# A change to a kernel

A Trainium2 kernel in raw Bass for eight cores. Each change is traced through the code before it is run; then its result is given, and at the end why.

## The inputs

From the reference program:

~~~python
kernel_name = 'mk_audio_tower_d2_tok_audfeat512_r4_4fab04'
~~~

The reference program's inputs, by name, type and shape, before any split over the cores:

~~~text
x: float32 [4, 750, 128]
L0_tok_W_z: float32 [128, 128, 2]
L0_tok_b_z: float32 [128]
L0_tok_W_f: float32 [128, 128, 2]
L0_tok_b_f: float32 [128]
L0_tok_W_o: float32 [128, 128, 2]
L0_tok_b_o: float32 [128]
L0_attn_Wqk: float32 [128, 256]
L0_attn_bqk: float32 [256]
L0_attn_Wv: float32 [128, 128]
L0_attn_bv: float32 [128]
L0_attn_Wo: float32 [128, 128]
L0_attn_bo: float32 [128]
L0_attn_rotations: float32 [8, 4, 16]
L0_ffn_router_w: float32 [128, 4]
L0_ffn_router_b: float32 [4]
L0_ffn_enc_w1: float32 [4, 128, 256]
L0_ffn_enc_b1: float32 [4, 256]
L0_ffn_enc_w2: float32 [4, 256, 256]
L0_ffn_enc_b2: float32 [4, 256]
L0_ffn_enc_g: float32 [4, 256]
L0_ffn_enc_beta: float32 [4, 256]
L0_ffn_attn_in_w: float32 [4, 256, 768]
L0_ffn_attn_in_b: float32 [4, 768]
L0_ffn_attn_out_w: float32 [4, 256, 256]
L0_ffn_attn_out_b: float32 [4, 256]
L0_ffn_lstm_wi_f: float32 [4, 256, 1024]
L0_ffn_lstm_wh_f: float32 [4, 256, 1024]
L0_ffn_lstm_b_f: float32 [4, 1024]
L0_ffn_lstm_wi_b: float32 [4, 256, 1024]
L0_ffn_lstm_wh_b: float32 [4, 256, 1024]
L0_ffn_lstm_b_b: float32 [4, 1024]
L0_ffn_sig_w1: float32 [4, 512, 256]
L0_ffn_sig_b1: float32 [4, 256]
L0_ffn_sig_w2: float32 [4, 256, 256]
L0_ffn_sig_b2: float32 [4, 256]
L0_ffn_tan_w1: float32 [4, 512, 256]
L0_ffn_tan_b1: float32 [4, 256]
L0_ffn_tan_w2: float32 [4, 256, 256]
L0_ffn_tan_b2: float32 [4, 256]
L0_ffn_dec_w1: float32 [4, 256, 256]
L0_ffn_dec_b1: float32 [4, 256]
L0_ffn_dec_w2: float32 [4, 256, 128]
L0_ffn_dec_b2: float32 [4, 128]
L0_ffn_dec_g: float32 [4, 128]
L0_ffn_dec_beta: float32 [4, 128]
L1_attn_W_Q: float32 [128, 128]
L1_attn_W_K: float32 [128, 128]
L1_attn_W_V: float32 [128, 128]
L1_ffn_pos_w: float32 [128, 1, 3]
L1_ffn_pos_b: float32 [128]
L1_ffn_qkv_w: float32 [384, 128]
L1_ffn_qkv_b: float32 [384]
L1_ffn_wo_w: float32 [128, 128]
L1_ffn_wo_b: float32 [128]
~~~

## The kernel

This version passes the check below. Parts that the changes do not touch are left out, as marked.

~~~python
from contextlib import ExitStack
import concourse.bass as bass
from concourse import mybir
ALU = mybir.AluOpType
ACT = mybir.ActivationFunctionType
F32 = mybir.dt.float32
F16 = mybir.dt.float16
BF16 = mybir.dt.bfloat16
AX = mybir.AxisListType.X
P = 128
B, T, E = 1, 749, 4
D_EXPERT = 2 * P
BANK = 512
# ... lines 14 to 17 left out
TH = -(-T // 2)
# ... lines 19 to 21 left out
QUAD = 4
# ... lines 23 to 35 left out
S = 107
GATE_COLS = 8
G_GATE, O_GATE = 4, 6
PIECES = ((0, 7), (7, S))
CHUNKS = ((0, TH), (TH, T))
CW = TH
XW = -(-TH // 2)
# ... lines 43 to 49 left out
def end_stage(nc, sems):
    nc.clear_and_free_semaphores(sems)
    nc.all_engine_barrier()
def stage_tok(nc, x, w_tok, b_tok, h_out):
    with ExitStack() as ctx:
        sems = []
        ctx.callback(end_stage, nc, sems)
        sb = lambda n, shape, dt=F32: ctx.enter_context(nc.sbuf_tensor(f"tok_{n}", shape, dt))
        def sem(n):
            sems.append(nc.alloc_semaphore(f"tok_{n}"))
            return sems[-1]
# ... lines 61 to 75 left out
        block = ctx.enter_context(nc.Block())
        @block.sync
        def _(sp):
            sp.dma_start(w_sb[:], w_tok).then_inc(w_loaded, 16)
            sp.dma_start(b_sb[:], b_tok).then_inc(w_loaded, 16)
            for b in range(B):
                sp.dma_start(x_sb[:, b], x[:, b]).then_inc(x_loaded[b], 16)
            for b in range(B):
                sp.wait_ge(step, 4 * b + 4)
                sp.dma_start(h_out[:, b], h_sb[:, b % 2]).then_inc(stored[b % 2], 16)
            sp.wait_ge(stored[0], 16)
        @block.tensor
        def _(pe):
            pe.wait_ge(w_loaded, 32)
            for b in range(B):
                pe.wait_ge(x_loaded[b], 16)
                for g in range(3):
                    if b:
                        pe.wait_ge(gate_out, 3 * (b - 1) + g + 1)
                    for lo, hi in COLS_OF:
                        for tap in range(2):
                            mm = nc.tensor.matmul(g_ps[g][:, lo:hi], w_sb[:, g, tap], x_sb[:, b, lo + tap:hi + tap],
                                                  start=(tap == 0), stop=(tap == 1))
                    mm.then_inc(gate_mm, 1)
        @block.scalar
        def _(act):
            for b in range(B):
                for g in range(3):
                    act.wait_ge(gate_mm, 3 * b + g + 1)
                    if b >= 2 and g == 0:
                        act.wait_ge(step, 4 * (b - 2) + 4)
                    nc.scalar.activation(gate[:, b % 2, g], g_ps[g][:, 0:T], ACT.Tanh if g == 0 else ACT.Sigmoid,
                                         bias=b_sb[:, g:g + 1]).then_inc(gate_out, 1)
        @block.vector
        def _(dve):
            for b in range(B):
                k = b % 2
                dve.wait_ge(gate_out, 3 * b + 3)
                nc.vector.tensor_tensor(fz[:, k], gate[:, k, 1], gate[:, k, 0], ALU.mult).then_inc(step, 1)
                dve.wait_ge(step, 4 * b + 1)
                nc.vector.tensor_tensor(inp[:, k], gate[:, k, 0], fz[:, k], ALU.subtract).then_inc(step, 1)
                dve.wait_ge(step, 4 * b + 2)
                nc.vector.tensor_tensor_scan(cell[:, k], gate[:, k, 1], inp[:, k], 0.0, ALU.mult, ALU.add).then_inc(step, 1)
                dve.wait_ge(step, 4 * b + 3)
                if b >= 2:
                    dve.wait_ge(stored[k], 16 * (b // 2))
                nc.vector.tensor_tensor(h_sb[:, k], gate[:, k, 2], cell[:, k], ALU.mult).then_inc(step, 1)
def stage_norm(nc, name, h_in, n_out, o_in=None, sum_in=None, w_o=None, cols=None, h_out=None, conv=False, pick=None,
               n_half=None, h_half=None):
    with ExitStack() as ctx:
        sems = []
        ctx.callback(end_stage, nc, sems)
        sb = lambda n, shape, dt=F32: ctx.enter_context(nc.sbuf_tensor(f"{name}_{n}", shape, dt))
        def sem(n):
            sems.append(nc.alloc_semaphore(f"{name}_{n}"))
            return sems[-1]
        norm = n_out is not None
        whole = conv or not norm
        pieces = ((0, h_in.shape[-1]),) if whole else ((0, TH), (T - TH, T))
# ... lines 135 to 147 left out
        o_sb = sb("o", [P, N, width])
# ... lines 149 to 161 left out
        h_done = sem("h_done")
# ... lines 163 to 176 left out
        block = ctx.enter_context(nc.Block())
# ... lines 178 to 246 left out
        def _(act):
            if norm:
                act.wait_ge(edge_done, 1)
            def square(b):
                act.wait_ge(d_done, b + 1)
                nc.scalar.activation(sq[:, b], d_sb[:, b], ACT.Square).then_inc(sq_done, 1)
            if norm:
                square(0)
            for b in range(N if norm else 0):
                if b + 1 < N:
                    square(b + 1)
                act.wait_ge(var_mm, b + 1)
                nc.scalar.activation(r_sb[:, b], v_ps[:, 0:width], ACT.Sqrt, bias=eps_sb[:]).then_inc(root_done, 1)
        @block.vector
        def _(dve):
# ... lines 262 to 286 left out
            for b in range(N):
# ... lines 288 to 297 left out
                done = n_done if conv else ready
# ... lines 299 to 317 left out
def stage_qkv(nc, name, src, w_qkv, cols, v_bias, q_parts, k_parts, v_aug, experts, heads, scale, q_src=None):
# ... lines 319 to 324 left out
    QK = 2 * MC
    with ExitStack() as ctx:
        sems = []
        ctx.callback(end_stage, nc, sems)
        sb = lambda n, shape, dt=F32: ctx.enter_context(nc.sbuf_tensor(f"{name}_{n}", shape, dt))
        def sem(n):
            sems.append(nc.alloc_semaphore(f"{name}_{n}"))
            return sems[-1]
# ... lines 333 to 339 left out
        part = sb("part", [P, QK, 3, T], BF16)
# ... lines 341 to 355 left out
        block = ctx.enter_context(nc.Block())
# ... lines 357 to 422 left out
        def _(act):
            for job in range(JOBS):
                for m in range(QK):
                    count = QK * job + m + 1
                    k = m % 2
                    act.wait_ge(whole_done, count + 1)
                    act.wait_ge(part_stored[m], job * 32 + 1)
                    nc.scalar.activation(part[:, m, 0, 0:width(m)], whole[:, k, 0:width(m)], ACT.Copy).then_inc(part_done[0], 1)
                    act.wait_ge(rest_done, count)
                    nc.scalar.activation(part[:, m, 1, 0:width(m)], rest[:, k, 0:width(m)], ACT.Copy).then_inc(part_done[1], 1)
        @block.vector
        def _(dve):
            nc.vector.memset(v_sb[:], 1.0).then_inc(ones_done, 1)
            dve.wait_ge(ones_done, 1)
            for job in range(JOBS):
# ... lines 438 to 444 left out
                for m in range(max(QK, NT)):
                    if m < QK:
                        k = m % 2
                        dve.wait_ge(qk_mm, QK * job + m + 1)
                        nc.vector.tensor_scalar(whole[:, k, 0:width(m)], qk_ps[k][:, 0:width(m)], col_sb[:, e, m:m + 1],
                                                scale if m < MC else 1.0, ALU.add, ALU.mult).then_inc(whole_done, 1)
# ... lines 451 to 460 left out
                    if m < QK:
                        dve.wait_ge(part_done[0], QK * job + m + 1)
                        nc.vector.tensor_tensor(rest[:, k, 0:width(m)], whole[:, k, 0:width(m)], part[:, m, 0, 0:width(m)], ALU.subtract).then_inc(rest_done, 1)
def stage_encode(nc, n_in, w1, w2, cols, e_out):
    D = D_EXPERT
    with ExitStack() as ctx:
        sems = []
        ctx.callback(end_stage, nc, sems)
        sb = lambda n, shape, dt=F32: ctx.enter_context(nc.sbuf_tensor(f"enc_{n}", shape, dt))
        def sem(n):
            sems.append(nc.alloc_semaphore(f"enc_{n}"))
            return sems[-1]
# ... lines 473 to 490 left out
        d_done, sq_done, y_done, h_done = sem("d_done"), sem("sq_done"), sem("y_done"), sem("h_done")
# ... lines 492 to 494 left out
        block = ctx.enter_context(nc.Block())
        @block.sync
        def _(sp):
            sp.dma_start(n_sb[:, 0], n_in[:, 0]).then_inc(n_loaded[0], 16)
            for e in range(E):
                sp.dma_start(w1_sb[:, e], w1[e]).then_inc(w_loaded[e], 16)
                sp.dma_start(w2_sb[:, e], w2[e].rearrange("(k p) n -> p k n", p=P)).then_inc(w_loaded[e], 16)
                sp.dma_start(col_sb[:, e], cols[e]).then_inc(w_loaded[e], 16)
            for b in range(1, B):
                sp.dma_start(n_sb[:, b], n_in[:, b]).then_inc(n_loaded[b], 16)
            for n in range(JOBS):
                sp.wait_ge(h_done, n * 2 + 2)
                sp.dma_start(e_out[n % E].rearrange("c p b t -> p c b t")[:, :, n // E:n // E + 1]
                             .rearrange("p c o t -> p c (o t)"), h_sb[:, n % 2]).then_inc(stored[n % 2], 16)
            for k in range(2):
                sp.wait_ge(stored[k], 16 * (JOBS // 2))
        @block.tensor
        def _(pe):
            pe.wait_ge(const_done, 1)
            def first(e):
# ... lines 515 to 546 left out
            first(0)
            second(0)
            first(1)
            for e in range(JOBS):
# ... lines 551 to 554 left out
                if e + 2 < JOBS:
                    first(e + 2)
        @block.scalar
        def _(act):
# ... lines 559 to 564 left out
            def scaled(e):
                for m in range(2):
                    act.wait_ge(y_done, e * 2 + m + 1)
                    act.wait_ge(stored[e % 2], 16 * (e // 2))
                    nc.scalar.activation(h_sb[:, e % 2, m], x_sb[:, e % 2, m], ACT.Identity, bias=col_sb[:, e % E, 6 + m:7 + m],
                                         scale=col_sb[:, e % E, 4 + m:5 + m]).then_inc(h_done, 1)
            def evacuate(e):
                for m in range(2):
                    act.wait_ge(x_mm, e * 2 + m + 1)
                    if e >= 2:
                        act.wait_ge(h_done, (e - 1) * 2)
# ... lines 576 to 596 left out
        def _(dve):
            nc.vector.memset(eps_sb[:], EPS)
            nc.vector.memset(avg[:], 1.0 / D).then_inc(const_done, 1)
            for e in range(JOBS):
                dve.wait_ge(mean_mm, e + 1)
                for m in range(2):
                    nc.vector.tensor_tensor(x_sb[:, e % 2, m], x_sb[:, e % 2, m], m_ps[:, 0:T], ALU.subtract
# ... lines 604 to 608 left out
                for m in range(2):
                    nc.vector.tensor_tensor(x_sb[:, e % 2, m], x_sb[:, e % 2, m], r_sb[:], ALU.mult).then_inc(y_done, 1)
def stage_lstm_inputs(nc, o_in, sum_in, w_o, w_i, cols, xw, wh, w_mv, half_scale, w_inv):
    D = D_EXPERT
    RAW = 4
    N = 2 * E
    with ExitStack() as ctx:
        sems = []
        ctx.callback(end_stage, nc, sems)
        sb = lambda n, shape, dt=F32: ctx.enter_context(nc.sbuf_tensor(f"xw_{n}", shape, dt))
        def sem(n):
            sems.append(nc.alloc_semaphore(f"xw_{n}"))
            return sems[-1]
        wo_sb = sb("wo", [P, E, 2, D])
        wi_sb = sb("wi", [P, E, 2, 2, 4 * D])
        col_sb = sb("cols", [P, E, 18])
        o_sb = sb("o", [P, 2, 2, XW])
        sum_sb = sb("sum", [P, 2, 2, XW])
        a_sb = sb("a", [P, 2, 2, XW])
        x_sb = sb("x", [P, 2, 2, XW, GATE_COLS])
        twice = sb("twice", [P, E, 18])
        raw = sb("raw", [P, RAW, 2 * 4 * D])
        peak = sb("peak", [P, 2 * E])
        most = sb("most", [P, 2 * E])
        scale = sb("scale", [P, 2 * E])
# ... lines 634 to 642 left out
        raw_loaded = [sem(f"raw_loaded{k}") for k in range(RAW)]
        peak_done, most_done, scale_step, scaled, hi_done, lo_done = (
            sem(n) for n in ("peak_done", "most_done", "scale_step", "scaled", "hi_done", "lo_done"))
        SCALE_STEPS = 5
        stored = [sem(f"stored{k}") for k in range(2)]
        start_from_one(nc, (a_out, stored, x_out,))
        block = ctx.enter_context(nc.Block())
        trips = len(XW_CHUNKS)
# ... lines 651 to 658 stand in the diff
                    lo, hi = XW_CHUNKS[i]
                    sp.dma_start(dst[:, e % 2, c, 0:hi - lo], src[e, 0].rearrange("(c p) t -> c p t", p=P)[c][:, lo:hi]
                                 ).then_inc(o_loaded[e % 2], 16)
        @block.sync
        def _(sp):
# ... lines 664 to 672 left out
            def trip(i, last):
                for e in range(E):
# ... lines 675 to 680 left out
                    for d in range(2):
                        sp.wait_ge(x_out, job * 16 + 8 * d + 8 + 1)
                        lo, hi = XW_CHUNKS[i]
                        sp.dma_start(xw[d, e][:, lo:hi].rearrange("p t g -> p (t g)"),
# ... lines 685 to 687 left out
            for k in range(2):
                sp.wait_ge(stored[k], 32 * half * trips + 1)
        @block.tensor
        def _(pe):
            for i in range(trips):
                lo, hi = XW_CHUNKS[i]
                wide = hi - lo
                def attend(e):
                    pe.wait_ge(w_loaded[e], 48)
                    pe.wait_ge(share_step, (i * E + e) * 2 + 2)
                    for m in range(2):
                        pe.wait_ge(a_out, ((i * E + e - 1) * 2 + m + 1 if e else i * (E * 2)) + 1)
                        for c in range(2):
                            mm = nc.tensor.matmul(a_ps[m][:, 0:wide], wo_sb[:, e, c, m * P:(m + 1) * P],
                                                  o_sb[:, e % 2, c, 0:wide], start=(c == 0), stop=(c == 1))
                        mm.then_inc(a_mm, 1)
                attend(0)
                for e in range(E):
                    job = i * E + e
                    for n in range(16):
                        d, m = divmod(n, 8)
# ... lines 709 to 720 left out
        def put_x(eng, i, e, n):
            d, m = divmod(n, 8)
            job = i * E + e
            eng.wait_ge(x_mm, job * 16 + n + 1)
            if n < 2:
                eng.wait_ge(stored[e % 2], i * (32 * half) + 32 * (e // 2) + 1)
# ... lines 727 to 729 left out
            is_g = G_GATE <= m < O_GATE
            return out, x_ps[n % 4][:, 0:hi - lo], (twice if is_g else col_sb)[:, e, bias:bias + 1], 2.0 if is_g else 1.0
        @block.gpsimd
        def _(pool):
            def load(n):
                if n >= RAW:
                    pool.wait_ge(lo_done, n - RAW + 1)
                pool.dma_start(raw[:, n % RAW], wh[n // E, n % E]).then_inc(raw_loaded[n % RAW], 16)
            pool.wait_ge(a_mm, 2)
            for n in range(RAW):
                load(n)
            for n in range(N):
                if n >= RAW - 1 and n + 1 < N:
                    load(n + 1)
                pool.wait_ge(peak_done, n + 1)
                nc.gpsimd.partition_all_reduce(most[:, n:n + 1], peak[:, n:n + 1], P, bass.bass_isa.ReduceOp.max).then_inc(most_done, 1)
        @block.scalar
        def _(act):
            act.wait_ge(twice_done, 1)
            for i in range(trips):
# ... lines 750 to 759 left out
                for e in range(E):
                    for n in range(16):
                        out, src, bias, scale = put_x(act, i, e, n)
                        nc.scalar.activation(out, src, ACT.Identity, bias=bias, scale=scale).then_inc(x_out, 1)
# ... lines 764 to 766 left out
                        if n == 12 and 2 <= job < N + 2:
                            act.wait_ge(scaled, 3 * (job - 1))
                            whole, high, _ = parts(job - 2)
                            nc.scalar.activation(high, whole, ACT.Copy).then_inc(hi_done, 1)
        @block.vector
        def _(dve):
# ... lines 773 to 775 left out
            def largest(n):
                dve.wait_ge(raw_loaded[n % RAW], 16 * (n // RAW + 1))
                nc.vector.tensor_reduce(peak[:, n:n + 1], raw[:, n % RAW], AX, ALU.max, apply_absolute_value=True).then_inc(peak_done, 1)
            def scales(n):
# ... lines 780 to 789 left out
                for half in range(2):
                    nc.vector.tensor_scalar(half_scale[:, d, half * E + e:half * E + e + 1], own, 0.5, None, ALU.mult).then_inc(scale_step, 1)
                dve.wait_ge(scale_step, base + 5)
                gates = raw[:, n % RAW].rearrange("p (x m c) -> p x m c", m=GATE_COLS, c=32)
                for (m0, m1), doubled in (((0, G_GATE), 1.0), ((G_GATE, O_GATE), 2.0), ((O_GATE, GATE_COLS), 1.0)):
                    nc.vector.tensor_scalar(gates[:, :, m0:m1], gates[:, :, m0:m1], inv, doubled, ALU.mult, ALU.mult).then_inc(scaled, 1)
            def low_parts(n):
                src, hi, lo = parts(n)
                dve.wait_ge(hi_done, n + 1)
                dve.wait_ge(scaled, 3 * n + 3)
                nc.vector.tensor_tensor(lo, src, hi, ALU.subtract).then_inc(lo_done, 1)
            for i in range(trips):
                lo, hi = XW_CHUNKS[i]
                wide = hi - lo
                def share(e):
                    dve.wait_ge(o_loaded[e % 2], i * (64 * half) + 64 * (e // 2 + 1))
                    flat = lambda x: x[:, e % 2, :, 0:wide]
                    nc.vector.reciprocal(flat(sum_sb), flat(sum_sb)).then_inc(share_step, 1)
                    dve.wait_ge(share_step, (i * E + e) * 2 + 1)
                    nc.vector.tensor_tensor(flat(o_sb), flat(o_sb), flat(sum_sb), ALU.mult).then_inc(share_step, 1)
# ... lines 810 to 818 left out
            dve.wait_ge(lo_done, N)
def stage_decode(nc, hist, spare, n_in, h_in, w_s1, w_s2, w_t1, w_t2, w_d1, w_d2, w_r, cols, h_out):
    D = D_EXPERT
    S1, S2, T1, T2, D1, D2, GG, BETA, RB = 0, 2, 4, 6, 8, 10, 11, 12, 13
    with ExitStack() as ctx:
        sems = []
        ctx.callback(end_stage, nc, sems)
        sb = lambda n, shape, dt=F32: ctx.enter_context(nc.sbuf_tensor(f"dec_{n}", shape, dt))
        def sem(n):
            sems.append(nc.alloc_semaphore(f"dec_{n}"))
            return sems[-1]
# ... lines 830 to 866 left out
        SOFT, FIN = 15, 5
        start_from_one(nc, (d_mm, dh_out, fin, g_done, gate_out, hid_out, log_mm, root_done, stored, v_mm, var_mm, x_out, y_mm,))
        block = ctx.enter_context(nc.Block())
        trips = len(CHUNKS)
        half = E // 2
# ... lines 872 to 905 left out
        def _(pe):
# ... lines 907 to 916 left out
            def trip(i, first_trip):
# ... lines 918 to 925 left out
                def first(e, ns):
# ... lines 927 to 987 left out
        def _(act):
# ... lines 989 to 1000 left out
            def trip(i, first_trip):
# ... lines 1002 to 1007 left out
                def hidden(e, ns):
                    job = i * E + e
                    for n in ns:
                        act.wait_ge(u_mm, job * 4 + n + 1)
                        act.wait_ge(v_mm, job * 4 + 1)
                        at = (S1, T1)[n // 2] + n % 2
# ... lines 1014 to 1019 left out
                for e in range(E):
                    job = i * E + e
                    for n in range(4):
                        act.wait_ge(v_mm, job * 4 + n + 2)
                        act.wait_ge(g_done, job * 2 + 1)
                        at = (S2, T2)[n // 2] + n % 2
# ... lines 1026 to 1040 left out
        def _(dve):
# ... lines 1042 to 1076 left out
            def trip(i, first_trip):
                wide = width(i)
                at = i * SOFT
# ... lines 1080 to 1131 left out
def stage_retention(nc, n_in, h_in, w_q, w_k, w_v, decay, h_out):
    TT = [(lo, min(lo + P, T)) for lo in range(0, T, P)]
    NT = len(TT)
    OFF = P * (NT - 1)
    with ExitStack() as ctx:
        sems = []
        ctx.callback(end_stage, nc, sems)
        sb = lambda n, shape, dt=F32: ctx.enter_context(nc.sbuf_tensor(f"ret_{n}", shape, dt))
        def sem(n):
            sems.append(nc.alloc_semaphore(f"ret_{n}"))
            return sems[-1]
# ... lines 1143 to 1159 left out
        block = ctx.enter_context(nc.Block())
        @block.sync
        def _(sp):
            for n, w in enumerate((w_q, w_k, w_v)):
                sp.dma_start(w_sb[:, n], w).then_inc(w_loaded, 16)
            sp.dma_start(dec_sb[:], decay).then_inc(w_loaded, 16)
            for b in range(B):
                sp.dma_start(n_sb[:, b], n_in[:, b]).then_inc(loaded[b], 16)
                sp.dma_start(h_sb[:, b], h_in[:, b]).then_inc(loaded[b], 16)
            for b in range(B):
                sp.wait_ge(ready, b + 1)
                sp.dma_start(h_out[:, b], h_sb[:, b]).then_inc(stored, 16)
            sp.wait_ge(stored, 16 * B)
# ... lines 1173 to 1211 left out
        def _(act):
            for b in range(B):
                for n in range(2):
                    act.wait_ge(qk_mm, 2 * b + n + 1)
                    nc.scalar.copy(qk[:, n], s_ps[n][:, 0:T]).then_inc(qk_out, 1)
                for c, (k0, k1) in enumerate(TT):
                    act.wait_ge(sd_done, NT * b + c + 1)
                    if NT * b + c >= 2:
                        act.wait_ge(a_done, NT * b + c - 1)
                    nc.scalar.activation(sg[0:k1 - k0, c % 2], sd[0:k1 - k0, c % 2], ACT.Sigmoid).then_inc(sg_done, 1)
        @block.vector
        def _(dve):
            for b in range(B):
# ... lines 1225 to 1229 left out
                def weighted(c):
# ... lines 1231 to 1234 left out
                    at = OFF - P * c
# ... lines 1236 to 1249 left out
def stage_softmax_attention(nc, name, q_parts, k_parts, v_aug, o_out, sum_out, units):
    with ExitStack() as ctx:
        sems = []
        ctx.callback(end_stage, nc, sems)
        sb = lambda n, shape, dt=F32: ctx.enter_context(nc.sbuf_tensor(f"{name}_{n}", shape, dt))
        def sem(n):
            sems.append(nc.alloc_semaphore(f"{name}_{n}"))
            return sems[-1]
# ... lines 1258 to 1272 left out
        HALVES = ((0, 375), (375, T))
# ... lines 1274 to 1279 left out
        turned = sem("turned")
# ... lines 1281 to 1310 left out
        block = ctx.enter_context(nc.Block())
# ... lines 1312 to 1358 left out
        def _(pe):
# ... lines 1360 to 1367 left out
            def weigh(k, c, part):
                lo, hi = PARTS[part]
                at = lo + (BANK - HALVES[1][0]) * (part // 2)
# ... lines 1371 to 1376 left out
            def unit(i, k, first, last):
                u = AHEAD * i + k
                g0 = N * u
                for n in range(N):
# ... lines 1381 to 1390 left out
                    key_tile, part = (n - 1) // QUAD - 1, (n - 1) % QUAD
# ... lines 1392 to 1413 left out
        def _(pool):
            nc.gpsimd.memset(k_sb[STACK:ROWS], 1.0).then_inc(ones_done, 1)
        @block.scalar
        def _(act):
            def unit(i, k, first, last):
                u = AHEAD * i + k
                for n in range(N):
                    c, h = divmod(n, QUAD)
                    act.wait_ge(key_ready, N * u + n + 1)
                    if h == 0 and not (first and k == 0 and c < 3):
                        act.wait_ge(summed, len(PARTS) * (TILES * u + c - 2))
                    nc.scalar.activation(probT[0:K_SIZE[c], c % 3, h], ring[(2 * n + 1) % 3][0:K_SIZE[c], 0:T], ACT.Exp
                                         ).then_inc(exp_done, 1)
            trip_kinds(act, unit)
# ... lines 1428 to 1477 left out
def stage_topk_attention(nc, name, q_parts, k_parts, v_aug, o_out, sum_out, ident, units):
    with ExitStack() as ctx:
        sems = []
        ctx.callback(end_stage, nc, sems)
        sb = lambda n, shape, dt=F32: ctx.enter_context(nc.sbuf_tensor(f"{name}_{n}", shape, dt))
        def sem(n):
            sems.append(nc.alloc_semaphore(f"{name}_{n}"))
            return sems[-1]
# ... lines 1486 to 1536 left out
        block = ctx.enter_context(nc.Block())
        pairs = units // 2
        @block.sync
        def _(sp):
# ... lines 1541 to 1552 left out
            for k in range(2):
                sp.wait_ge(o_stored[k], STORES * pairs + 1)
        @block.tensor
        def _(pe):
            pe.wait_ge(const_loaded, 16)
            for i in range(pairs):
# ... lines 1559 to 1570 left out
                def turn(n):
                    pe.wait_ge(sel_done, base + n + 1)
                    for half in range(2):
                        if n >= 1:
                            pe.wait_ge(t_copied[half], base + n)
                        for c in range(3 * half, 3 * half + 3):
                            mm = nc.tensor.transpose(t_ps[half][0:K_SIZE[c], (c - 3 * half) * P:(c - 3 * half + 1) * P],
                                                     prob[:, n % 2, c * P:c * P + K_SIZE[c]], id_sb[:])
                        mm.then_inc(t_ready[half], 1)
                def weigh(m):
                    k, t = divmod(m, Q_TILES)
                    for half in range(2):
                        pe.wait_ge(t_copied[half], base + QUAD * (m + 1))
# ... lines 1584 to 1594 left out
                for n in range(N):
                    if n + 3 < N:
                        logits(n + 3)
                    turn(n)
# ... lines 1599 to 1602 left out
                for half in range(2):
                    pe.wait_ge(t_copied[half], base + N)
                pe.wait_ge(u_copied, ubase + 2 * Q_TILES)
        @block.gpsimd
        def _(pool):
            for i in range(pairs):
                N = 2 * TPU
                base = i * N
                for n in range(N):
                    pool.wait_ge(exp_left_done, base + n + 1)
                    pool.wait_ge(exp_done, base + n + 1)
                    if n >= 2:
                        for half in range(2):
                            pool.wait_ge(t_ready[half], base + n - 1)
                    nc.gpsimd.tensor_tensor(prob[:, n % 2], expo[:, n % 2], expo_left[:, n % 2], ALU.subtract).then_inc(sel_done, 1)
        @block.scalar
        def _(act):
            for i in range(pairs):
                N = 2 * TPU
                base, ubase = i * N, i * (2 * Q_TILES)
                def copy_halves(n):
                    t, h = divmod(n, QUAD)
# ... lines 1625 to 1652 left out
        def _(dve):
            for i in range(pairs):
                N = 2 * TPU
                base, ubase = i * N, i * (2 * Q_TILES)
                def copy_sums(m):
                    k, t = divmod(m, Q_TILES)
# ... lines 1659 to 1667 left out
                def minus_maximum(n):
# ... lines 1669 to 1671 left out
                    nc.vector.tensor_scalar(negmax[:, n % 2:n % 2 + 1], best[:, n % 2, 0, 0:1], -1.0, None, ALU.mult
# ... lines 1673 to 1687 left out
                    dve.wait_ge(second_done, base + n + 1)
                    nc.vector.memset(pause[:, n % 2, 2:3], 0.0)
                    nc.vector.match_replace(left[:, n % 2], best[:, n % 2, 1], left[:, n % 2], TAKEN
                                            ).then_inc(left_done, 1)
                copy_sums(2 * Q_TILES - 2)
# ... lines 1693 to 1705 stand in the diff
        o_sb = sb("o", [P, D, 2 * E])
# ... lines 1707 to 1839 stand in the diff
    def attention(name, src, w, cols, v_bias, experts, heads, scale, own=None):
        units = experts * B * heads // QUAD
        queries = T if own is None else TH
        q = scratch(f"{name}_q", (units, 3, QUAD * HD, queries), BF16)
        k = scratch(f"{name}_k", (units, 3, QUAD * HD, T), BF16)
# ... lines 1845 to 1847 left out
        stage_qkv(nc, f"{name}p", src, w, cols, v_bias, q, k, v, experts, heads, scale, own)
# ... lines 1849 to 1858 left out
    by_expert = lambda pair: [o.rearrange("(e b g) r t -> e b (g r) t", e=E, b=B) for o in pair]
# ... lines 1860 to 1862 left out
    stage_norm(nc, "norm1", h0, n1, *by_batch(o0), a["wo0"], a["cols_o0"], h1)
    enc = scratch("enc", (E, 2, P, B, T))
    stage_encode(nc, n1, a["enc_w1"], a["enc_w2"], a["cols_enc"], enc)
    oe = attention("atte", enc, a["attn_in_w"], a["cols_qkve"], a["bve"], E, 16, 1.0 / 4.0)
    xw = scratch("xw", (2, E, P, T, GATE_COLS))
# ... lines 1868 to 1879 stand in the diff
    stage_retention(nc, n2, h2, a["w_q1"], a["w_k1"], a["w_v1"], a["decay"], h3)
    stage_norm(nc, "norm3", h3, n3, cols=a["cols_o1"], conv=True, pick=a["pick"], n_half=n_own, h_half=h_own)
    o1 = attention("att1", as_source(n3), a["w_qkv1"], a["cols_qkv1"], a["bv1"], 1, 8, float(P) ** -0.5, own=n_own)
    stage_norm(nc, "norm4", h_own.rearrange("p (b t) -> p b t", b=B), None, *by_batch(o1), a["wo1"], a["cols_o1"], out)
def kernel(**inputs):
    import numpy as np
    import concourse.bacc as bacc
    from concourse.bass_utils import run_bass_kernel_spmd as run
    g = {k: np.asarray(v) for k, v in inputs.items()}
    ffn = lambda n: g["L0_ffn_" + n]
    columns = lambda v: v.reshape(-1, P).T
    ecolumns = lambda v: v.reshape(E, -1, P).transpose(0, 2, 1)
    zero = np.zeros((P, 1), np.float32)
    tiles = lambda w: w.reshape(E, 2, P, GATE_COLS, 4, 32).transpose(0, 2, 1, 4, 3, 5).reshape(E, P, -1)
# ... lines 1894 to 1897 left out
    arrays = {
# ... lines 1899 to 1901 left out
        "cols_qkv0": columns(g["L0_attn_bqk"])[None],
        "bv0": g["L0_attn_bv"][None],
        "wo0": g["L0_attn_Wo"],
        "cols_o0": np.concatenate([columns(g["L0_attn_bo"])] + [zero] * 4, axis=1),
# ... lines 1906 to 1921 left out
        "cols_o1": np.concatenate([columns(g["L1_ffn_wo_b"]), columns(g["L1_ffn_pos_b"]), g["L1_ffn_pos_w"][:, 0]], axis=1),
        "w_qkv1": g["L1_ffn_qkv_w"].T[None],
        "cols_qkv1": columns(g["L1_ffn_qkv_b"][:2 * P])[None],
# ... lines 1925 to 1940 left out
    r = run(nc, feeds, core_ids=list(range(CORES)))
    own = [r.results[c]["out"][:, 0].T for c in range(CORES)]
    return np.stack([np.concatenate([own[2 * b], own[2 * b + 1][2 * TH - T:]]) for b in range(BATCHES)])
~~~

## The check

Each version is built for the chip and then run in the instruction-level simulator with its race detector on. The run must end, and the outputs must be finite and agree with the reference within bounds. A version can fail by a data race, a semaphore race, a deadlock, NaN or inf, wrong values, a read of memory that it has not written, or a refusal by the build. The simulator fills memory that was never written with NaN and refuses most reads of bytes that still belong to an earlier tile.

## Change 1, to the kernel above

~~~diff
--- before.py
+++ after.py
@@ -651,8 +651,8 @@
         half = E // 2
         def parts(n):
             d, e = divmod(n, E)
-            pairs = w_mv[:, d, e].rearrange("p k j m w c -> p (k j m) w c")
-            return raw[:, n % RAW].rearrange("p (x c) -> p x c", c=32), pairs[:, :, 0], pairs[:, :, 1]
+            pairs = w_mv[:, d, e].rearrange("p k j w x -> p (k j) w x")
+            return raw[:, n % RAW].rearrange("p (y x) -> p y x", x=GATE_COLS * 32), pairs[:, :, 0], pairs[:, :, 1]
         def put_o(sp, i, e):
             for c in range(2):
                 for dst, src in ((o_sb, o_in), (sum_sb, sum_in)):
@@ -1693,13 +1693,19 @@
                 copy_sums(2 * Q_TILES - 1)
 def stage_lstm(nc, w_mv, half_scale, w_inv, xw, hist):
     SLOT = 16
-    PARTS_IN = 4
+    PARTS_IN = 2
+    WIN = 3 * SLOT
     D = 2
-    PARTS_KEPT = ((0, S - 2), (S - 2, S))
+    N_CHUNKS = T // S
     with ExitStack() as ctx:
+        sems = []
+        ctx.callback(end_stage, nc, sems)
         sb = lambda n, shape, dt=F32: ctx.enter_context(nc.sbuf_tensor(f"lstm_{n}", shape, dt))
-        xw_sb = sb("xw", [P, D, E, S, GATE_COLS])
-        h_st = sb("h_st", [P, D, E, 2 * 32 + 1], F16)
+        def sem(n):
+            sems.append(nc.alloc_semaphore(f"lstm_{n}"))
+            return sems[-1]
+        xw_sb = sb("xw", [P, 2, D, E, S, GATE_COLS])
+        h_st = sb("h_st", [P, D, E * (2 * WIN + 1) + SLOT], F16)
         zt = sb("zt", [P, D, 2, GATE_COLS, (PARTS_IN + 1) * SLOT])
         z_sb = sb("z", [P, D, GATE_COLS * E])
         gates = sb("gates", [P, D, GATE_COLS * E])
@@ -1707,133 +1713,144 @@
         o_scaled = sb("o_scaled", [P, D, 2 * E])
         prod = sb("prod", [P, D, 4 * E])
         tc_sb = sb("tc", [P, D, 2 * E])
-        run = sb("run", [P, D, 2 * E, S])
         z_ps = [ctx.enter_context(nc.psum_tensor(f"lstm_z_ps{d}", [P, BANK], F32)) for d in range(D)]
-        zeroed = nc.alloc_semaphore("lstm_zeroed")
-        flat = [h_st[:, d].rearrange("p e x -> p (e x)") for d in range(D)]
-        stationary = lambda d, e, k: flat[d][:, (2 * e + k) * 32:(2 * e + k + 1) * 32]
-        columns = lambda d, part: (h_st[:, d, :, 0:64].rearrange("p e (k y) -> p e k y", k=2)[:, :, :, part * SLOT]
-                                   .rearrange("p e k -> p k e"))
+        zeroed = sem("zeroed")
+        xw_loaded, xw_put, z_ready, turned, z_done, o_turned, zo_done, tanh_done, o_done, prod_done, c_done, tc_done, o_ready = (
+            [sem(f"{n}{d}") for d in range(D)]
+            for n in ("xw_loaded", "xw_put", "z_ready", "turned", "z_done", "o_turned", "zo_done", "tanh_done", "o_done", "prod_done",
+                      "c_done", "tc_done", "o_ready"))
+        hi_done, now_done, lo_done = ([sem(f"{n}{d}") for d in range(D)] for n in ("hi_done", "now_done", "lo_done"))
+        kept = sem("kept")
+        block = ctx.enter_context(nc.Block())
+        def window(d, e, k):
+            return (2 * e + k) * WIN
+        def lo_then_hi(d, e, k):
+            at = window(d, e, k)
+            return h_st[:, d, at:at + 2 * SLOT]
+        def hi_alone(d, e, k):
+            at = window(d, e, k) + SLOT
+            return h_st[:, d, at:at + 2 * SLOT]
+        def columns(d, part):
+            shifted = h_st[:, d, 0:E * (2 * WIN + 1)].rearrange("p (e x) -> p e x", e=E)
+            return shifted[:, :, 0:2 * WIN].rearrange("p e (k y) -> p k e y", k=2)[:, :, :, part * SLOT]
         by_expert = lambda x: x.rearrange("p (k e) -> p k e", e=E)
+        def time(d, j):
+            return j if d == 0 else T - 1 - j
         def slot(d, j):
-            return j if d == 0 else S - 1 - j
-        def slots(d, k):
-            a, b = PIECES[k]
-            return (a, b) if d == 0 else (S - b, S - a)
-        with nc.Block() as block:
-            @block.vector
-            def _(dve):
-                nc.vector.memset(h_st[:], 0.0).then_inc(zeroed, 1)
-                nc.vector.memset(gates[:], 0.0).then_inc(zeroed, 1)
-                dve.wait_ge(zeroed, 2)
-        end_stage(nc, [zeroed])
-        with nc.Fori(0, T // S) as i:
-            sems = []
-            def sem(n):
-                sems.append(nc.alloc_semaphore(f"lstm_{n}"))
-                return sems[-1]
-            xw_loaded = [[sem(f"xw_loaded{d}_{k}") for k in range(len(PIECES))] for d in range(D)]
-            xw_put, z_ready, turned, z_done, o_turned, zo_done, tanh_done, o_done, prod_done, c_done, h_factors, h_done, lo_done = (
-                [sem(f"{n}{d}") for d in range(D)]
-                for n in ("xw_put", "z_ready", "turned", "z_done", "o_turned", "zo_done", "tanh_done", "o_done", "prod_done",
-                          "c_done", "h_factors", "h_done", "lo_done"))
-            kept = sem("kept")
-            first_t = [i * S, i * -S + (T - S)]
-            with nc.Block() as block:
-                @block.sync
-                def _(sp):
-                    for k in range(len(PIECES)):
-                        for d in range(D):
-                            a, b = slots(d, k)
-                            sp.dma_start(xw_sb[:, d, :, a:b], xw[d].rearrange("e p t g -> p e t g")[:, :, bass.ds(first_t[d] + a, b - a)]
-                                         ).then_inc(xw_loaded[d][k], 16)
-                @block.tensor
-                def _(pe):
-                    for j in range(S):
-                        for d in range(D):
-                            if j:
-                                pe.wait_ge(lo_done[d], j)
-                            for e in range(E):
-                                for k in range(2):
-                                    for tile in range(4):
-                                        mm = nc.tensor.matmul(z_ps[d][32 * tile:32 * tile + 32], stationary(d, e, k),
-                                                              w_mv[:, d, e, k, tile].rearrange("p m w c -> p (m w c)"),
-                                                              start=(e == 0 and k == 0), stop=(e == E - 1 and k == 1))
-                            mm.then_inc(z_ready[d], 1)
-                @block.gpsimd
-                def _(pool):
-                    for j in range(S):
-                        for d in range(D):
-                            for k, (start, _) in enumerate(PIECES):
-                                if j == start:
-                                    pool.wait_ge(xw_loaded[d][k], 16)
-                            if j >= 2:
-                                pool.wait_ge(zo_done[d], j - 1)
-                            nc.gpsimd.tensor_copy(zt[:, d, j % 2, :, PARTS_IN * SLOT:PARTS_IN * SLOT + E],
-                                                  xw_sb[:, d, :, slot(d, j)].rearrange("p e m -> p m e")).then_inc(xw_put[d], 1)
-                    for k, (start, end) in enumerate(PARTS_KEPT):
-                        for d in range(D):
-                            a, b = (start, end) if d == 0 else (S - end, S - start)
-                            pool.wait_ge(h_done[d], 2 * end)
-                            for half in range(2):
-                                nc.gpsimd.tensor_tensor(
-                                    hist[:, d, half * E:(half + 1) * E, bass.ds(first_t[d] + a, b - a)],
-                                    run[:, d, half * E:(half + 1) * E, a:b],
-                                    w_inv[:, d * E:(d + 1) * E].rearrange("p (e o) -> p e o", o=1).to_broadcast([P, E, b - a]), ALU.mult
-                                ).then_inc(kept, 1)
-                    pool.wait_ge(kept, 2 * D * len(PARTS_KEPT))
-                @block.scalar
-                def _(act):
-                    for j in range(S):
-                        for d in range(D):
-                            act.wait_ge(z_done[d], j + 1)
-                            nc.scalar.activation(gates[:, d, 0:O_GATE * E], z_sb[:, d, 0:O_GATE * E], ACT.Tanh, scale=0.5
-                                                 ).then_inc(tanh_done[d], 1)
-                            act.wait_ge(zo_done[d], j + 1)
-                            nc.scalar.activation(o_sb[:, d], z_sb[:, d, O_GATE * E:], ACT.Tanh, scale=0.5
-                                                 ).then_inc(o_done[d], 1)
-                            act.wait_ge(c_done[d], j + 1)
-                            nc.scalar.activation(tc_sb[:, d], gates[:, d, O_GATE * E:], ACT.Tanh, scale=0.5).then_inc(h_factors[d], 1)
-                @block.vector
-                def _(dve):
-                    for j in range(S):
-                        for d in range(D):
-                            i_f, g_c = gates[:, d, 0:4 * E], gates[:, d, 4 * E:8 * E]
-                            c = gates[:, d, 6 * E:8 * E]
-                            o, tc = by_expert(o_scaled[:, d]), by_expert(tc_sb[:, d])
-                            now = by_expert(run[:, d, :, slot(d, j)])
-                            def turn(m0, m1):
-                                return nc.vector.transpose(zt[:, d, j % 2, m0:m1, 0:PARTS_IN * SLOT], z_ps[d][:, m0 * 64:m1 * 64])
-                            def total(m0, m1):
-                                terms = zt[:, d, j % 2, m0:m1].rearrange("p m (x n) -> p m n x", n=SLOT)[:, :, 0:E]
-                                return nc.vector.tensor_reduce(z_sb[:, d, m0 * E:m1 * E].rearrange("p (m e) -> p m e", e=E), terms,
-                                                               AX, ALU.add)
-                            if j == 0:
-                                dve.wait_ge(xw_put[d], 1)
-                            dve.wait_ge(z_ready[d], j + 1)
-                            turn(0, O_GATE).then_inc(turned[d], 1)
-                            turn(O_GATE, O_GATE + 1).then_inc(o_turned[d], 1)
-                            dve.wait_ge(turned[d], j + 1)
-                            total(0, O_GATE).then_inc(z_done[d], 1)
-                            turn(O_GATE + 1, GATE_COLS).then_inc(o_turned[d], 1)
-                            dve.wait_ge(o_turned[d], 2 * j + 2)
-                            total(O_GATE, GATE_COLS).then_inc(zo_done[d], 1)
-                            dve.wait_ge(tanh_done[d], j + 1)
-                            nc.vector.scalar_tensor_tensor(prod[:, d], i_f, 1.0, g_c, ALU.add, ALU.mult).then_inc(prod_done[d], 1)
-                            dve.wait_ge(prod_done[d], j + 1)
-                            nc.vector.scalar_tensor_tensor(c, prod[:, d, 2 * E:4 * E], 0.5, prod[:, d, 0:2 * E], ALU.mult, ALU.add
-                                                           ).then_inc(c_done[d], 1)
-                            if j + 1 < S:
-                                dve.wait_ge(xw_put[d], j + 2)
-                            dve.wait_ge(o_done[d], j + 1)
-                            nc.vector.scalar_tensor_tensor(o_scaled[:, d], o_sb[:, d], 1.0, half_scale[:, d], ALU.add, ALU.mult
-                                                           ).then_inc(h_factors[d], 1)
-                            dve.wait_ge(h_factors[d], 2 * j + 2)
-                            nc.vector.tensor_tensor(columns(d, 0), o, tc, ALU.mult).then_inc(h_done[d], 1)
-                            nc.vector.tensor_tensor(now, o, tc, ALU.mult).then_inc(h_done[d], 1)
-                            dve.wait_ge(h_done[d], 2 * j + 2)
-                            nc.vector.tensor_tensor(columns(d, 1), now, columns(d, 0), ALU.subtract).then_inc(lo_done[d], 1)
-            end_stage(nc, sems)
+            return j % S if d == 0 else S - 1 - j % S
+        def pieces(i):
+            return PIECES if i == 0 else ((0, S),)
+        def loads_before(j):
+            i, at = divmod(j, S)
+            done = len(PIECES) - 1 + i
+            return 16 * (done + 1 if i else (2 if at >= PIECES[1][0] else 1))
+        @block.sync
+        def _(sp):
+            for i in range(N_CHUNKS):
+                for a, b in pieces(i):
+                    for d in range(D):
+                        if i >= 2:
+                            sp.wait_ge(xw_put[d], S * (i - 1))
+                        lo, hi = (a, b) if d == 0 else (S - b, S - a)
+                        first = i * S if d == 0 else T - (i + 1) * S
+                        sp.dma_start(xw_sb[:, i % 2, d, :, lo:hi], xw[d].rearrange("e p t g -> p e t g")[:, :, first + lo:first + hi]
+                                     ).then_inc(xw_loaded[d], 16)
+        @block.tensor
+        def _(pe):
+            pe.wait_ge(zeroed, 2)
+            for j in range(T):
+                for d in range(D):
+                    if j:
+                        pe.wait_ge(hi_done[d], j)
+                    for e in range(E):
+                        for k in range(2):
+                            for tile in range(4):
+                                nc.tensor.matmul(z_ps[d][32 * tile:32 * tile + 32, 0:GATE_COLS * 32], hi_alone(d, e, k),
+                                                 w_mv[:, d, e, k, tile, 1], start=(e == 0 and k == 0), stop=False)
+                    if j:
+                        pe.wait_ge(lo_done[d], j)
+                    for e in range(E):
+                        for k in range(2):
+                            for tile in range(4):
+                                mm = nc.tensor.matmul(z_ps[d][32 * tile:32 * tile + 32, 0:GATE_COLS * 32], lo_then_hi(d, e, k),
+                                                      w_mv[:, d, e, k, tile, 0], start=False, stop=(e == E - 1 and k == 1))
+                    mm.then_inc(z_ready[d], 1)
+        @block.gpsimd
+        def _(pool):
+            def keep(i, d, half):
+                pool.wait_ge(lo_done[d], S * (i + 1))
+                first = i * S if d == 0 else T - (i + 1) * S
+                there = hist[:, d, half * E:(half + 1) * E, first:first + S]
+                nc.gpsimd.tensor_tensor(there, there, w_inv[:, d * E:(d + 1) * E].rearrange("p (e o) -> p e o", o=1).to_broadcast([P, E, S]),
+                                        ALU.mult).then_inc(kept, 1)
+            for j in range(T):
+                for d in range(D):
+                    if j % S == 0 or j == PIECES[1][0]:
+                        pool.wait_ge(xw_loaded[d], loads_before(j))
+                    if j >= 2:
+                        pool.wait_ge(zo_done[d], j - 1)
+                    nc.gpsimd.tensor_copy(zt[:, d, j % 2, :, PARTS_IN * SLOT:PARTS_IN * SLOT + E],
+                                          xw_sb[:, j // S % 2, d, :, slot(d, j)].rearrange("p e m -> p m e")).then_inc(xw_put[d], 1)
+                if j >= S and 3 <= j % S < 7:
+                    d, half = divmod(j % S - 3, 2)
+                    keep(j // S - 1, d, half)
+            for d in range(D):
+                for half in range(2):
+                    keep(N_CHUNKS - 1, d, half)
+            pool.wait_ge(kept, 4 * N_CHUNKS)
+        @block.scalar
+        def _(act):
+            for j in range(T):
+                for d in range(D):
+                    act.wait_ge(z_done[d], j + 1)
+                    nc.scalar.activation(gates[:, d, 0:O_GATE * E], z_sb[:, d, 0:O_GATE * E], ACT.Tanh, scale=0.5
+                                         ).then_inc(tanh_done[d], 1)
+                    act.wait_ge(zo_done[d], j + 1)
+                    nc.scalar.activation(o_sb[:, d], z_sb[:, d, O_GATE * E:], ACT.Tanh, scale=0.5).then_inc(o_done[d], 1)
+                    act.wait_ge(c_done[d], j + 1)
+                    nc.scalar.activation(tc_sb[:, d], gates[:, d, O_GATE * E:], ACT.Tanh, scale=0.5).then_inc(tc_done[d], 1)
+        @block.vector
+        def _(dve):
+            nc.vector.memset(h_st[:], 0.0).then_inc(zeroed, 1)
+            nc.vector.memset(gates[:], 0.0).then_inc(zeroed, 1)
+            dve.wait_ge(zeroed, 2)
+            for j in range(T):
+                for d in range(D):
+                    i_f, g_c = gates[:, d, 0:4 * E], gates[:, d, 4 * E:8 * E]
+                    c = gates[:, d, 6 * E:8 * E]
+                    o, tc = by_expert(o_scaled[:, d]), by_expert(tc_sb[:, d])
+                    now = by_expert(hist[:, d, :, time(d, j)])
+                    def turn(m0, m1):
+                        return nc.vector.transpose(zt[:, d, j % 2, m0:m1, 0:PARTS_IN * SLOT], z_ps[d][:, m0 * 32:m1 * 32])
+                    def total(m0, m1):
+                        terms = zt[:, d, j % 2, m0:m1].rearrange("p m (x n) -> p m n x", n=SLOT)[:, :, 0:E]
+                        return nc.vector.tensor_reduce(z_sb[:, d, m0 * E:m1 * E].rearrange("p (m e) -> p m e", e=E), terms, AX, ALU.add)
+                    if j == 0:
+                        dve.wait_ge(xw_put[d], 1)
+                    dve.wait_ge(z_ready[d], j + 1)
+                    turn(0, O_GATE).then_inc(turned[d], 1)
+                    dve.wait_ge(turned[d], j + 1)
+                    total(0, O_GATE).then_inc(z_done[d], 1)
+                    turn(O_GATE, GATE_COLS).then_inc(o_turned[d], 1)
+                    dve.wait_ge(o_turned[d], j + 1)
+                    total(O_GATE, GATE_COLS).then_inc(zo_done[d], 1)
+                    dve.wait_ge(tanh_done[d], j + 1)
+                    nc.vector.scalar_tensor_tensor(prod[:, d], i_f, 1.0, g_c, ALU.add, ALU.mult).then_inc(prod_done[d], 1)
+                    dve.wait_ge(prod_done[d], j + 1)
+                    nc.vector.scalar_tensor_tensor(c, prod[:, d, 2 * E:4 * E], 0.5, prod[:, d, 0:2 * E], ALU.mult, ALU.add
+                                                   ).then_inc(c_done[d], 1)
+                    if j + 1 < T:
+                        dve.wait_ge(xw_put[d], j + 2)
+                    dve.wait_ge(o_done[d], j + 1)
+                    nc.vector.scalar_tensor_tensor(o_scaled[:, d], o_sb[:, d], 1.0, half_scale[:, d], ALU.add, ALU.mult
+                                                   ).then_inc(o_ready[d], 1)
+                    dve.wait_ge(o_ready[d], j + 1)
+                    dve.wait_ge(tc_done[d], j + 1)
+                    nc.vector.tensor_tensor(columns(d, 1), o, tc, ALU.mult).then_inc(hi_done[d], 1)
+                    nc.vector.tensor_tensor(now, o, tc, ALU.mult).then_inc(now_done[d], 1)
+                    dve.wait_ge(hi_done[d], j + 1)
+                    dve.wait_ge(now_done[d], j + 1)
+                    nc.vector.tensor_tensor(columns(d, 0), now, columns(d, 1), ALU.subtract).then_inc(lo_done[d], 1)
 def audio_tower(nc, a, out):
     def scratch(name, shape, dt=F32):
         return nc.dram_tensor(f"scratch_{name}", list(shape), dt, kind="Internal").ap()
@@ -1868,12 +1885,12 @@
     recurrent = ExitStack()
     with recurrent:
         keep = lambda name, shape, dt=F32: recurrent.enter_context(nc.sbuf_tensor(f"lstm_{name}", shape, dt))
-        w_mv = keep("w_mv", [P, 2, E, 2, 4, GATE_COLS, 2, 32], F16)
+        w_mv = keep("w_mv", [P, 2, E, 2, 4, 2, GATE_COLS * 32], F16)
         half_scale, w_inv = keep("half_scale", [P, 2, 2 * E]), keep("w_inv", [P, 2 * E])
         stage_lstm_inputs(nc, *by_expert(oe), a["attn_out_w"], (a["wi_f"], a["wi_b"]), a["cols_xw"], xw, a["wh"], w_mv, half_scale, w_inv)
         hist = keep("hist", [P, 2, 2 * E, T])
         stage_lstm(nc, w_mv, half_scale, w_inv, xw, hist)
-        spare = w_mv[:].rearrange("p d e k j m w c -> p (d e k j m w c)").bitcast(F32)
+        spare = w_mv[:].rearrange("p d e k j w x -> p (d e k j w x)").bitcast(F32)
         stage_decode(nc, hist, spare, n1, h1, a["sig_w1"], a["sig_w2"], a["tan_w1"], a["tan_w2"], a["dec_w1"], a["dec_w2"],
                      a["router_w"], a["cols_dec"], h2)
     stage_norm(nc, "norm2", h2, n2)
~~~

### Trace

1. The diff, hunk by hunk.
   - `parts(n)`: `w_mv` is viewed as `p (k j) w x`, `raw` as `p (y x)` with x = 256.
   - `stage_lstm` head: PARTS_IN 4 to 2, WIN = 48, `xw_sb` doubled by `[P, 2, D, E, S, GATE_COLS]`, `h_st` 404 F16 per direction, `run` removed.
   - Semaphores: allocated once; `xw_loaded` goes from one per direction and piece to one per direction; `h_factors` and `h_done` split into `o_ready`, `tc_done`, `hi_done`, `now_done`.
   - Loop: `nc.Fori` over 7 chunks becomes a full unroll over T = 749.
   - PE: two 256-column passes, `hi_alone` then `lo_then_hi`. DVE writes `hist` directly; Pool scales it in place.
   - `audio_tower`: `w_mv` becomes `[P, 2, E, 2, 4, 2, 256]`, and `spare` follows.

2. Does the weight layout still match? `tiles` orders each row as k, tile, gate, 32, so `raw` has 2·4 = 8 groups of 256. `pairs[:, :, 0]` is `[P, 8, 256]`; the strides of k (2048) and j (512) merge. High goes to w = 0, low to w = 1. PE reads `w_mv[:, d, e, k, tile, 1]`, a contiguous 256. The `spare` view holds 32768 F16 as before. The shapes agree.

3. Do the windows in `h_st` line up? `columns(d, part)` addresses e·97 + k·48 + 16·part, which is `window(d, e, k)` + e + 16·part. For e = 3, k = 1 the window is 336; lo lands at 339, hi at 355. `lo_then_hi` reads 336:368, so columns e and 16+e are lo and hi. `hi_alone` reads 352:384, inside 404: column e is hi, and 16..31 stay zero from the memset. No column write reaches offset 32..47 of any window. Row e collects hi·w_lo + lo·w_hi and row 16+e collects hi·w_hi, so the sum is the wanted one.

4. Transpose and sum: `z_ps[d][:, m0 * 32:m1 * 32]` in 32×32 blocks gives `zt[..., m, 0:32]`; xw is at 32:36 of 48. `total` splits 48 as 3×16 and takes n in 0:4, so it reads e, 16+e, 32+e. All three are written, and the unwritten 36:48 is never read.

5. PSUM: `start` is true at e = 0, k = 0 of `hi_alone`, once for each of four tiles. The Trainium skill's PSUM page makes the cleared region bank × quadrants, and each tile is one quadrant, so no tile clears another's bits. The other passes have `start=False`, and each d has its own 2 KiB tensor. PE at j+1 overwrites after `hi_done[d]` ≥ j+1, which DVE raises after waiting `o_turned[d]`, so both turns have read the bank.

6. May PE read `h_st` in `hi_alone` while DVE writes lo? The lo bytes sit at window + 0..3, and the read starts at window + 16: disjoint. The hi write at step j follows `dve.wait_ge(z_ready[d], j + 1)`, on the last matmul, and matmuls complete in program order. DVE also reads hi beside PE, read against read. Closed by disjoint offsets and that wait.

7. Small tiles. `tc_sb` is rewritten at j+1 after `c_done` j+2, which comes after DVE's `now_done` and `hi_done` waits at j. `o_scaled` and `tc_sb` are covered by `o_ready` and `tc_done`. `zt[j%2]` is guarded by `zo_done[d]` ≥ j−1 on Pool. `gates` is rewritten only after `prod_done`. Initial memsets: PE waits `zeroed` 2, and ACT follows through `z_done`. No open access here.

8. `hist`: Pool `keep` waits `lo_done[d]` ≥ 107(i+1), after every `now` write and read of that chunk; later DVE writes use other time columns. At j = 110 Pool needs 107 and has put steps through 110, so there is no cycle. In all, 7·4 = 28 increments meet `4 * N_CHUNKS`.

9. Space: w_mv 65536 + hist 47936 + xw_sb 54784 + zt 6144 + h_st 1616, about 176,000 bytes, plus under 2 KiB of small tiles. That leaves ample room below about 208 KiB. Semaphores: 34 here.

10. `xw_sb` reuse: chunk i ≥ 2 waits `xw_put[d]` ≥ 107(i−1). For i = 2 that is 107, every copy of chunk 0 out of slot 0. The overwrite is ordered.

11. Now the loads' own semaphore. SP issues for direction 0: chunk 0 piece (0, 7), piece (7, 107), then chunk 1, each `.then_inc(xw_loaded[d], 16)`. The only SP wait is `if i >= 2`, so these three DMAs can be in flight together on one semaphore. Pool waits `loads_before(0)` = 16, `loads_before(7)` = 32 and `loads_before(107)` = 48. The totals match (8 loads, 128 at i = 6), so nothing hangs.

12. Does 16 mean that piece 0 landed? The skill's DMA page says the 16 are separate increments from engines finishing independently, that completion is not FIFO per issuing engine, and that two DMAs in flight on one semaphore can fill each other's count. So 16 can be reached with, say, 15 from piece 0 and 1 from piece 1. Pool would then copy `xw_sb[:, 0, d, :, slot(d, 0)]` before those bytes landed. Is there another line ordering piece 0? SP has none between pieces, and Pool's only other wait at j = 0 is absent (`j >= 2`).

13. The removed code had `xw_loaded[d][k]`, one semaphore per piece, each waited to its own 16. Other printed stages wait for a full total (`w_loaded[e], 48`) or use one semaphore per slot (`raw_loaded[k]`). The change drops that separation. It recurs: at steady state chunk i+1 is issued while the wait for chunk i may be pending, for example 32 against piece 1 and chunk 1.

14. Weighing. Arithmetic, layout, space and engine ordering all close. The first doubtful event is Pool's wait for 16 at j = 0, which increments of several DMAs can meet on every schedule. The underlying data hazard on `xw_sb` is the same fault, but the ambiguous wait is the more direct report. If the detector took DMAs of one queue as completing in order, the version would pass. The forecast is a semaphore race on `xw_loaded`.

Verdict before the run: it fails with a semaphore race (chance of passing: 30 in 100).

### Result

The version failed with a semaphore race.

~~~text
SemaphoreRace: Pool (I-109495) waits for semaphore $101 lstm_xw_loaded0 >= 16, which can be met by SP (I-10599) (incremented it to 16) and also by SP (I-10603) (incremented it to 48): on hardware the wait may pass after either.
~~~

## Trying a fix

Step 12 found this: `lstm_xw_loaded0` >= 16 is Pool's `loads_before(0)` wait; SP's I-10599 is direction 0's first load, and I-10603, reaching 48, its chunk 1 load. The repair tried here keeps unordered loads off one semaphore: one for the first piece, one per `xw_sb` slot.

~~~diff
--- before.py
+++ after.py
@@ -1716,7 +1716,8 @@
         z_ps = [ctx.enter_context(nc.psum_tensor(f"lstm_z_ps{d}", [P, BANK], F32)) for d in range(D)]
         zeroed = sem("zeroed")
-        xw_loaded, xw_put, z_ready, turned, z_done, o_turned, zo_done, tanh_done, o_done, prod_done, c_done, tc_done, o_ready = (
+        xw_loaded = [[sem(f"xw_loaded{d}_{k}") for k in range(3)] for d in range(D)]
+        xw_put, z_ready, turned, z_done, o_turned, zo_done, tanh_done, o_done, prod_done, c_done, tc_done, o_ready = (
             [sem(f"{n}{d}") for d in range(D)]
-            for n in ("xw_loaded", "xw_put", "z_ready", "turned", "z_done", "o_turned", "zo_done", "tanh_done", "o_done", "prod_done",
+            for n in ("xw_put", "z_ready", "turned", "z_done", "o_turned", "zo_done", "tanh_done", "o_done", "prod_done",
                       "c_done", "tc_done", "o_ready"))
         hi_done, now_done, lo_done = ([sem(f"{n}{d}") for d in range(D)] for n in ("hi_done", "now_done", "lo_done"))
@@ -1741,8 +1742,6 @@
         def pieces(i):
             return PIECES if i == 0 else ((0, S),)
-        def loads_before(j):
-            i, at = divmod(j, S)
-            done = len(PIECES) - 1 + i
-            return 16 * (done + 1 if i else (2 if at >= PIECES[1][0] else 1))
+        def load_sem(d, i, a):
+            return xw_loaded[d][2 if i == 0 and a == 0 else i % 2]
         @block.sync
         def _(sp):
@@ -1755,5 +1754,5 @@
                         first = i * S if d == 0 else T - (i + 1) * S
                         sp.dma_start(xw_sb[:, i % 2, d, :, lo:hi], xw[d].rearrange("e p t g -> p e t g")[:, :, first + lo:first + hi]
-                                     ).then_inc(xw_loaded[d], 16)
+                                     ).then_inc(load_sem(d, i, a), 16)
         @block.tensor
         def _(pe):
@@ -1787,5 +1786,5 @@
                 for d in range(D):
                     if j % S == 0 or j == PIECES[1][0]:
-                        pool.wait_ge(xw_loaded[d], loads_before(j))
+                        pool.wait_ge(load_sem(d, j // S, j % S), 16 * (j // S // 2 + 1))
                     if j >= 2:
                         pool.wait_ge(zo_done[d], j - 1)
~~~

Chunk i + 2 shares a semaphore with chunk i, but SP issues it only after `xw_put[d]` shows that Pool passed chunk i's wait. The counts are 16 for each of the first three loads, then 32, 32, 48, 48 and 64, so no wait hangs. Four more semaphores make 38 in this stage. The remaining risk is a fault in the unrolled loop that this report hid; the other waits look ordered by engine handshakes. Chance of passing: 84 in 100.

The patched version passed the check.

The run confirms that the semaphore race is gone and that no second fault showed; the patched version was not run on a chip. The patch cures the fault. SP issues the same loads behind the same `xw_put[d]` waits, and Pool waits at the same steps, so no overlap between loads and the recurrence is given up. The price is four semaphores. The printed lines show no other place to mend.

## Why change 1 failed

The deciding rule comes from the Trainium skill's DMA page: a DMA's 16 increments come from engines finishing independently, so DMAs in flight on one semaphore fill each other's count. Before the change each piece had its own semaphore, and `end_stage(nc, sems)` ended every trip. A chip could be harmed (not run): Pool may copy `xw_sb` before it lands.

The trace in hindsight. The forecast was right. Steps 11 and 12 decided it, and both hold. Step 12 illustrates the mixing with piece 1, while the message pairs the first load with chunk 1's, which step 11 had listed as in flight. The result settles step 14's doubt: the checker does not take same-queue DMAs as completing in order. Step 13's recurrence in later chunks is the same fault, and the patched version lacks it because adjacent chunks use different semaphores.

To carry over. When a loop's per-piece DMA semaphores are merged into one running count, check for each wait whether a DMA that it does not count is ordered neither after that wait nor after the increments that it counts. If there is one, put it on another semaphore, hold its issue until the wait has passed, or let the wait count it too.
